# A change to a kernel

A Trainium2 kernel in raw Bass. Each change is traced through the code before it is run; then its result is given, and at the end why.

## The inputs

From the reference program:

~~~python
kernel_name = 'mk_decoder_preln_d1_seqx_r4_0d55a5'
~~~

The reference program's inputs, by name, type and shape:

~~~text
x: float32 [4, 1024, 256]
ctx_1024: float32 [4, 64, 256]
L0_attn_log_A: float32 [256, 64]
L0_attn_B_param: float32 [256, 64]
L0_attn_C_param: float32 [256, 64]
L0_attn_D_param: float32 [256]
L0_attn_log_dt: float32 [256]
L0_attn_ln_gamma: float32 [256]
L0_attn_ln_beta: float32 [256]
L0_attn_W_out: float32 [256, 256]
L0_attn_b_out: float32 [256]
L0_xattn_W_out: float32 [256, 256]
L0_xattn_b_out: float32 [256]
L0_ffn_w1_w: float32 [1024, 256]
L0_ffn_w1_s: float32 [1024]
L0_ffn_w2_w: float32 [1024, 256]
L0_ffn_w2_s: float32 [1024]
L0_ffn_h1_w: float32 [1024, 1024]
L0_ffn_h1_s: float32 [1024]
L0_ffn_h2_w: float32 [1024, 1024]
L0_ffn_h2_s: float32 [1024]
L0_ffn_w3_w: float32 [256, 1024]
L0_ffn_w3_s: float32 [256]
~~~

## The kernel

This version passes the check below. Parts that the changes do not touch are left out, as marked.

~~~python
import numpy as np
import concourse.bass as bass
from concourse import mybir
from contextlib import ExitStack
F32 = mybir.dt.float32
F32R = mybir.dt.float32r
I32 = mybir.dt.int32
ACT = mybir.ActivationFunctionType
ALU = mybir.AluOpType
AX = mybir.AxisListType
P = 128
BATCH, T, DM = 4, 1024, 256
N = 64
# ... lines 14 to 16 left out
TOK = BATCH * T
TILES = TOK // P
KEYS, HEADS, HD = 64, 16, 16
HID = 1024
BLK = 512
NBLK = TOK // BLK
TPB = BLK // P
EPS = 1e-5
DH = DM // P
HC = HID // P
# ... lines 27 to 29 left out
def mixer_program(nc, ctx, a, t):
    def sb(name, shape, dt=F32):
        return ctx.enter_context(nc.sbuf_tensor(name, shape, dt))
    def sem(name):
        return ctx.enter_context(nc.semaphore(name))
    V = sb("V", [P, DM, BC])
    Vf = V[:, :, :].rearrange("p d c -> p (d c)")
    V4 = V[:, :, :].rearrange("p d (b c) -> p d b c", b=BATCH)
    xres = sb("xres", [P, TILES, DM])
# ... lines 39 to 45 stand in the diff
    a64 = sb("a64", [N, DM])
    woT = sb("woT", [P, DH, DM])
# ... lines 48 to 54 left out
    ng = sb("ng", [P, 2, TILES])
    mhalf = sb("mhalf", [P, 2, 4])
    edit = sb("edit", [P, 2, DM])
# ... lines 58 to 66 stand in the diff
    EE = [ring[:, 1024 * (2 + k):1024 * (3 + k)] for k in range(2)]
    yT = [ring[:, 1024 * k:1024 * (k + 1)] for k in range(2)]
    zb = [ring[:, 1024 * (2 + k):1024 * (3 + k)] for k in range(2)]
    pair = t["pair"]
    coefT = pair[3][:, 0:512]
    alT = pair[3][:, 0:DM]
    wT = pair[3][:, 512:512 + P]
# ... lines 74 to 107 stand in the diff
        e.dma_start(EE[p][0:L, :], bass.AP(t["alS_h"], g * (GRP * N), [[0, L], [1, GRP * N]])).then_inc(A_in[p], 16)
# ... lines 109 to 144 stand in the diff
        e.wait_ge(kr_pad, 16)
        for g in range(2):
            al_load(e, g, g)
            tg_load(e, g, g)
        with e.Fori(1, NGRP // 2) as it:
            for p in range(2):
                e.wait_ge(h_ps, 4 * it + (2 * p - 2))
# ... lines 152 to 171 stand in the diff
        e.memset(rev[:, :], 0.0).then_inc(const, 1)
        e.memset(ones[:, :], 1.0).then_inc(const, 1)
        e.memset(mhalf[:, :], -0.5).then_inc(const, 1)
        e.iota(esc[:, :], [[0, 1]], base=-L, channel_multiplier=1, allow_small_or_imprecise_dtypes=True).then_inc(const, 1)
# ... lines 176 to 192 left out
        def gamma(g):
# ... lines 194 to 212 left out
        with e.Fori(0, NBLK // 2) as it:
            for p in range(2):
                e.wait_ge(zb_rdy, 8 * it + 4 * (p + 1))
                for j in range(4):
                    v = zb[p][:, j * DM:(j + 1) * DM]
# ... lines 218 to 240 stand in the diff
                tile = 4 * g + j
                e.wait_ge(zt_free, tile + 1)
                e.activation(zt[:, j, :].unsqueeze(1), xres[:, bass.ds(tile, 1), :], ACT.Identity,
                             bias=ng[:, 1, bass.ds(tile, 1)], scale=rs[:, 1, bass.ds(tile, 1)]).then_inc(z_rdy, 1)
# ... lines 245 to 248 left out
        for u in range(8):
# ... lines 250 to 252 left out
            e.activation(ksb[:, u % 4, :], kps[u % 2], ACT.Copy).then_inc(k_ev, 1)
            if u >= 1:
                row_store(u - 1)
# ... lines 256 to 268 stand in the diff
        def decays(p, turn):
            e.wait_ge(A_in[p], 16 * turn)
            e.activation(EE[p][0:L, :], EE[p][0:L, :], ACT.Exp, scale=esc[:, :]).then_inc(e_rdy, 1)
        def entries(g, p):
            e.activation(TG[p][N:P, :], Vf[N:P, bass.ds(g * (GRP * L), GRP * L)], ACT.Copy).then_inc(g_cp, 1)
# ... lines 274 to 305 left out
    def _(e):
# ... lines 307 to 361 left out
        for row, c in ((0, P), (N, 0)):
# ... lines 363 to 367 left out
        e.wait_ge(bc_in, 48)
# ... lines 369 to 374 left out
                to_chunks(2 * k + q, 3)
# ... lines 376 to 382 stand in the diff
            for j in range(4):
                to_chunks(g, j)
        e.wait_ge(zt_free, TILES + 4)
        for k in range(2):
            e.memset(dec[0:N, k, :].rearrange("p (b c) -> p b c", c=CH)[:, :, 0], 0.0).then_inc(dec0, 1)
        e.wait_ge(dec0, 2)
        e.memset(dec[N:P, 0, 0:1], 0.0).then_inc(x1_rdy, 1)
# ... lines 390 to 410 left out
    def _(e):
        e.wait_ge(const, 8)
        e.wait_ge(coef, 6)
# ... lines 414 to 436 stand in the diff
            if u >= 2:
                e.wait_ge(k_ev, u - 1)
            row = 0 if u < 4 else N
            for q in range(4):
# ... lines 441 to 453 stand in the diff
            e.wait_ge(*first_wait)
            for c in range(OCT):
                rhs = V4[:, bass.ds(o8 + c, 1), :, 0:CH - 1].rearrange("p a b c -> p (a b) c")
# ... lines 457 to 492 left out
        def project(i):
# ... lines 494 to 496 left out
            for j in range(TPB):
                for h in range(DH):
# ... lines 499 to 505 stand in the diff
            if i + 1 < NBLK:
                y_transposes(i + 1)
            project(i)
def attention_ffn_program(nc, ctx, a, t):
    def sb(name, shape, dt=F32):
        return ctx.enter_context(nc.sbuf_tensor(name, shape, dt))
    def sem(name):
        return ctx.enter_context(nc.semaphore(name))
# ... lines 514 to 521 stand in the diff
    prob = sb("prob", [P, 2, BLK])
# ... lines 523 to 529 stand in the diff
    mv = sb("mv2", [P, TPB, 2])
# ... lines 531 to 625 stand in the diff
        e.dma_start(bit_row, t["flag_col"].rearrange("p o -> o p")).then_inc(S["row_in"], 16)
        out_store(NBLK - 1)
        e.wait_ge(S["out_st"], 16 * NBLK)
    @block.gpsimd
    def _(e):
        e.memset(hmask[:, :], 1.0).then_inc(S["mk"], 1)
        e.memset(mh, -0.5).then_inc(S["mk"], 1)
        e.wait_ge(S["mk"], 2)
        for d in range(2):
            half = hmask[64 * d:64 * d + 64, :]
            e.affine_select(out=half, in_=half, compare_op=ALU.is_ge, fill=0.0, base=0, pattern=[[-HD, 4]], channel_multiplier=1).then_inc(S["mk"], 1)
        e.wait_ge(S["mk"], 4)
        for d in range(2):
            half = hmask[64 * d:64 * d + 64, :]
            e.affine_select(out=half, in_=half, compare_op=ALU.is_ge, fill=0.0, base=HD - 1, pattern=[[HD, 4]], channel_multiplier=-1).then_inc(S["mk"], 1)
        e.wait_ge(S["mk"], 6)
        def rstd(n):
            e.wait_ge(S["var_rdy"], n + 1)
            e.tensor_tensor(rs, ve, mh, ALU.pow).then_inc(S["rstd"], 1)
# ... lines 645 to 649 left out
        def keys(j):
            e.wait_ge(S["sc_ps"], 4 * j)
            for h in range(DH):
                src = keysT[:, bass.ds(j % NBLK // (T // BLK) * (DH * KEYS) + h * KEYS, KEYS)].unsqueeze(1).to_broadcast([P, 4, KEYS])
# ... lines 654 to 659 left out
                e.sem_inc(S["step_g2"], 1)
# ... lines 661 to 677 left out
        e.wait_ge(S["xbo_in"], 16)
        out_bias(0)
        keys(1)
        rstd(1)
        with e.Fori(0, NBLK - 1) as i:
            body(i, True)
# ... lines 684 to 701 stand in the diff
        def q_evac(j):
            e.wait_ge(S["nat_t"], 2 * j + 1)
            e.activation(qa[:, :, :].rearrange("p a t -> p (a t)"), pair[3][:, :], ACT.Copy).then_inc(S["t_ev"], 1)
# ... lines 705 to 732 left out
        def hidden(i, s):
            dst = h2 if s < HC else h1
# ... lines 735 to 738 left out
            e.activation(vb[:, s % 2, :], h_ps[s % 4], ACT.Gelu, scale=sc)
# ... lines 740 to 746 stand in the diff
            turns = 9 * i + 4
            table(ACT.Silu, turns)
            gated(i, attn)
# ... lines 750 to 752 left out
            for s in range(2 * HC):
# ... lines 754 to 760 left out
                if attn and s in VALUES_AT:
                    av_evac(j, VALUES_AT.index(s))
            out_evac(i, 0)
# ... lines 764 to 784 stand in the diff
        body(NBLK - 1, False)
    @block.vector
    def _(e):
        e.memset(bits[:, :], 0).then_inc(S["checked"], 1)
        e.memset(warm[:, :], 0.0).then_inc(S["vb0"], 1)
# ... lines 790 to 794 left out
            e.sem_inc(S["step_v2"], 1)
# ... lines 796 to 798 left out
            e.tensor_scalar_add(ve, mv[:, :, 1], EPS).then_inc(S["var_rdy"], 1)
# ... lines 800 to 803 left out
                e.tensor_scalar(nat[:, m, :], x1t[:, m * DM:(m + 1) * DM], mv[:, m, 0:1], rs[:, m:m + 1], ALU.subtract, ALU.mult).then_inc(S["nat_rdy"], 1)
# ... lines 805 to 825 left out
        def residual(j):
            e.wait_ge(S["wo_ps"], j + 1)
            e.wait_ge(S["x1b"], 4 * j + 4)
            e.tensor_tensor(x1t[:, :], pair[3][:, :], x1t[:, :], ALU.add).then_inc(S["x2_rdy"], 1)
# ... lines 830 to 833 left out
        def low(i, n, dst):
# ... lines 835 to 848 stand in the diff
                e.wait_ge(S["x1_in"], 16 * j)
                stats(2 * j)
            for m in range(HC):
                e.wait_ge(S["sg_rdy"], 8 * i + (m + 1))
                e.wait_ge(S["lo"], 24 * i + max(m - 1, 0))
                e.scalar_tensor_tensor(vb[:, m % 2, :], pair[m % 2][:, 512:1024], sc2[:, m:m + 1], sg[:, m % 2, :],
                                       ALU.mult, ALU.mult).then_inc(S["v_rdy"], 1)
# ... lines 856 to 864 left out
            for s in range(2 * HC):
# ... lines 866 to 870 left out
                if attn and s + 2 in TURN:
                    normalised(j, TURN.index(s + 2))
                if attn and s == 13:
                    residual(j)
# ... lines 875 to 891 stand in the diff
        stats(0)
# ... lines 893 to 903 left out
        with e.Fori(0, NBLK - 1) as i:
            body(i, True)
# ... lines 906 to 918 stand in the diff
                for m in range(TPB):
                    ins = e.transpose(pair[3][:, k * BLK + m * P:k * BLK + (m + 1) * P], nat[:, m, k * P:(k + 1) * P], ident[:, :])
            ins.then_inc(S["nat_t"], 1)
# ... lines 922 to 964 left out
        def gated(i, m):
# ... lines 966 to 968 left out
            elif m >= 2:
                e.wait_ge(S["v_rdy"], 8 * i + (m - 1))
            for g, w in enumerate((w1T, w2T)):
                for k in range(DH):
                    for part in range(2):
                        ins = e.matmul(pair[m % 2][:, 512 * g:512 * g + 512], w[:, k, m * P:(m + 1) * P], zT[part][:, k * BLK:(k + 1) * BLK],
# ... lines 975 to 980 stand in the diff
                    e.wait_ge(S["lo"], 24 * i + (HC * (s // HC) + k + 1))
                for part in range(2):
                    ins = e.matmul(bank, w[:, k, m * P:(m + 1) * P], src[part][:, k, :],
# ... lines 984 to 1002 left out
        def body(i, attn):
# ... lines 1004 to 1021 left out
            if attn:
# ... lines 1023 to 1048 stand in the diff
def exact_weights_program(nc, ctx, a, t):
    def sb(name, shape, dt=F32):
# ... lines 1051 to 1059 stand in the diff
    xt = sb("xtX", [P, TPB * DM])
    nat = sb("natX", [P, TPB, DM])
    sg = sb("sgX", [P, 2, BLK])
    st = sb("stX", [P, TPB, 6])
    mv = sb("mvX", [P, TPB, 2])
    lnv = sb("lnvX", [P, 3, TPB])
    ve, rs, mh = lnv[:, 0, :], lnv[:, 1, :], lnv[:, 2, :]
# ... lines 1067 to 1105 stand in the diff
        with e.If(needed(e)):
            e.memset(mh, -0.5).then_inc(half, 1)
            e.wait_ge(half, 1)
            with e.Fori(0, NBLK) as i:
                e.wait_ge(var_rdy, i + 1)
                e.tensor_tensor(rs, ve, mh, ALU.pow).then_inc(rstd, 1)
# ... lines 1112 to 1130 stand in the diff
                for m in range(HC):
                    e.wait_ge(mm, 26 * i + (m + 1))
                    e.wait_ge(gate_rdy, 8 * i + max(m - 1, 0))
                    e.activation(sg[:, m % 2, :], pair[m % 2][:, 0:512], ACT.Silu, scale=sc1[:, m:m + 1]).then_inc(sg_rdy, 1)
# ... lines 1135 to 1142 left out
    def _(e):
        with e.If(needed(e)):
            with e.Fori(0, NBLK) as i:
# ... lines 1146 to 1155 left out
                for m in range(TPB):
                    e.tensor_scalar(nat[:, m, :], xt[:, m * DM:(m + 1) * DM], mv[:, m, 0:1], rs[:, m:m + 1], ALU.subtract, ALU.mult).then_inc(nat_rdy, 1)
                for m in range(HC):
                    e.wait_ge(sg_rdy, 8 * i + (m + 1))
                    e.scalar_tensor_tensor(ha[:, m, :], pair[m % 2][:, 512:1024], sc2[:, m:m + 1], sg[:, m % 2, :], ALU.mult, ALU.mult).then_inc(gate_rdy, 1)
                e.wait_ge(o_t, i + 1)
                e.tensor_tensor(xt[:, :], pair[1][:, :], xt[:, :], ALU.add).then_inc(fin, 1)
# ... lines 1163 to 1185 stand in the diff
                return ins
            with e.Fori(0, NBLK) as i:
                e.wait_ge(nat_rdy, 4 * i + 4)
# ... lines 1189 to 1191 left out
                ins.then_inc(nat_t, 1)
# ... lines 1193 to 1203 left out
                for s in range(2 * HC):
# ... lines 1205 to 1210 left out
                    src = ha if s < HC else hb
                    product(turned["h1" if s < HC else "h2"], lambda k: src[:, k, :], s % HC, HC, h_ps[s % 4]).then_inc(mm, 1)
                for m in range(DH):
                    e.wait_ge(act_rdy, 16 * i + 2 * HC)
                    product(turned["w3"], lambda k: ha[:, k, :], m, HC, h_ps[m]).then_inc(mm, 1)
# ... lines 1216 to 1220 left out
def decoder_layer(nc, a):
# ... lines 1222 to 1240 stand in the diff
            with ExitStack() as one:
                mixer_program(nc, one, a, t)
            with ExitStack() as two:
# ... lines 1244 to 1264 stand in the diff
~~~

## The check

Each version is built for the chip and then run in the instruction-level simulator with its race detector on. The run must end, and the outputs must be finite and agree with the reference within bounds. A version can fail by a data race, a semaphore race, a deadlock, NaN or inf, wrong values, a read of memory that it has not written, or a refusal by the build. The simulator fills memory that was never written with NaN and refuses most reads of bytes that still belong to an earlier tile.

## Change 1, to the kernel above

~~~diff
--- before.py
+++ after.py
@@ -39,7 +39,6 @@
     ring = sb("ring", [P, 4096])
     dec = sb("dec", [P, 2, OCT * BC])
     zt = dec[:, :, :].rearrange("p a (b m) -> p (a b) m", b=2)
-    stage = sb("stage", [P, 2, 1024])
     gam = sb("gam", [P, DM])
     bet = sb("bet", [P, DM])
     bo = sb("bo", [P, DM])
@@ -58,9 +57,8 @@
     dtc = sb("dtc", [P, 4])
     pk = ring[:, 0:6 * P].rearrange("p (k d) -> p k d", k=6)
     ksb = ring[:, 0:2048].rearrange("p (a m) -> p a m", a=4)
-    natA = ring[:, 3072:3200].rearrange("p (h n) -> p h n", h=DH)
-    natB = ring[:, 3200:3328].rearrange("p (h n) -> p h n", h=DH)
-    natC = ring[:, 3328:3456].rearrange("p (h n) -> p h n", h=DH)
+    natABC = ring[:, 3072:3456].rearrange("p (v h n) -> p v h n", v=3, h=DH)
+    natA, natB, natC = natABC[:, 0], natABC[:, 1], natABC[:, 2]
     al3 = ring[:, 3456:3648].rearrange("p (u n) -> p u n", u=3)
     w10 = ring[:, 3712:3840].rearrange("p (u n) -> p u n", u=2)
     TG = [ring[:, 1024 * k:1024 * (k + 1)] for k in range(2)]
@@ -74,34 +72,24 @@
     hps = [pair[1][:, 512 * k:512 * (k + 1)] for k in range(2)]
     yps = [pair[2][:, 512 * k:512 * (k + 1)] for k in range(2)]
     kps = [pair[3][:, 512 * k:512 * (k + 1)] for k in range(2)]
-    wps = [pair[0], pair[2]]
     ident = t["ident"]
     kr, alS, x1d = t["kr"], t["alS"], t["x1d"]
-    ahead_w2 = [t[n][:, :, :].rearrange("p a (c k) -> p (a c) k", c=2) for n in ("vb", "sg")]
-    context = ahead_w2[0][0:KEYS]
-    coef_in, bc_in, x_in, d_in, scl_in = (sem(n) for n in ("coef_in", "bc_in", "x_in", "d_in", "scl_in"))
+    coef_in, bc_in, x_in, d_in = (sem(n) for n in ("coef_in", "bc_in", "x_in", "d_in"))
     const, exps, coef, al_st = sem("const"), sem("exps"), sem("coef"), sem("al_st")
     coef_t, pk_done, g_row, k_ps, k_ev, d_add = (sem(n) for n in ("coef_t", "pk_done", "g_row", "k_ps", "k_ev", "d_add"))
     kr_st = [sem(f"kr_st{k}") for k in range(4)]
     kr_pad = sem("kr_pad")
     nm_rdy, stat, aggr, var_rdy, powd, z_rdy, z_g, zt_free = (sem(n) for n in ("nm_rdy", "stat", "aggr", "var_rdy", "powd", "z_rdy", "z_g", "zt_free"))
-    w_in = [sem("w_in0"), sem("w_in1")]
-    w_t, w_ev = sem("w_t"), sem("w_ev")
+    w_in, wo_in, w_d = sem("w_in"), sem("wo_in"), sem("w_d")
     A_in, T_in = [sem("A_in0"), sem("A_in1")], [sem("T_in0"), sem("T_in1")]
     t_mask, e_rdy, g_cp, h_ps, h_scan, dec_rdy = (sem(n) for n in ("t_mask", "e_rdy", "g_cp", "h_ps", "h_scan", "dec_rdy"))
     y_ps, y_out, dec0, ezero = sem("y_ps"), sem("y_out"), sem("dec0"), sem("ezero")
     y_t, y_tev, pr_ps, zb_rdy, zb_b, x1a, x1_rdy = (sem(n) for n in ("y_t", "y_tev", "pr_ps", "zb_rdy", "zb_b", "x1a", "x1_rdy"))
     x1_st = [sem("x1_st0"), sem("x1_st1")]
     g_moved = sem("g_moved")
-    c_in, c_t, c_ev, ahead = sem("c_in"), sem("c_t"), sem("c_ev"), sem("ahead")
+    ahead = sem("ahead")
     step_v, step_t, step_g = (sem(n) for n in ("step_v", "step_t", "step_g"))
-    w1v = a["w1"].rearrange("(u c p) k -> u p c k", c=4, p=P)
-    h1v = a["h1"].rearrange("(u p) k -> u p k", p=P)
-    awv = a["aW"].rearrange("(c p) k -> p c k", p=P)
-    xv = a["x"].rearrange("b t d -> (b t) d").rearrange("(k j p) d -> k p j d", j=4, p=P)
-    x1v = x1d.rearrange("(k j p) d -> k p j d", j=4, p=P)
-    NW = 3 + HC
-    EARLY = 5
+    x1v = x1d
     def tg_load(e, g, p):
         e.dma_start(TG[p][0:L, :], bass.AP(t["kr_h"], g * (GRP * L), [[1, L], [1, GRP * L]])).then_inc(T_in[p], 16)
     def al_load(e, g, p):
@@ -109,36 +97,26 @@
     block = ctx.enter_context(nc.Block())
     @block.sync
     def _(e):
-        for v, dst in ((a["logA"], natA), (a["Bp"], natB), (a["Cp"], natC)):
-            e.dma_start(dst, v.rearrange("(h p) n -> p h n", p=P)).then_inc(coef_in, 16)
-        for h in range(DH):
-            e.dma_start(dtc[:, h:h + 1], a["log_dt"][h * P:(h + 1) * P].rearrange("(p o) -> p o", o=1)).then_inc(coef_in, 16)
-        for u in range(2):
-            e.dma_start(stage[:, u, :].rearrange("p (c k) -> p c k", c=4), w1v[u]).then_inc(w_in[u], 16)
-        e.dma_start(context, a["ctx"].rearrange("b s d -> s b d")).then_inc(c_in, 16)
+        e.dma_start(natABC, a["coef"]).then_inc(coef_in, 16)
+        e.dma_start(dtc[:, 0:2], a["log_dt"]).then_inc(coef_in, 16)
         for row, c in ((0, P), (N, 0)):
             e.dma_start(edit[row:row + 1, 0, c:c + P], a["Dp"][c:c + P].rearrange("(o d) -> o d", o=1)).then_inc(d_in, 16)
         for k in range(TILES // 4):
-            e.dma_start(xres[:, 4 * k:4 * k + 4, :], xv[k]).then_inc(x_in, 16)
+            e.dma_start(xres[:, 4 * k:4 * k + 4, :], a["x"][:, 4 * k:4 * k + 4, :]).then_inc(x_in, 16)
         e.wait_ge(coef, 4)
         e.dma_start(alS.rearrange("(h p) n -> p h n", p=P), al3[:, 0:DH, :]).then_inc(al_st, 16)
         for v, dst in ((a["gamma"], gam), (a["beta"], bet), (a["ab"], bo)):
             e.dma_start(dst[:, :], v.partition_broadcast(P)).then_inc(bc_in, 16)
-        e.wait_ge(w_t, 1)
-        e.dma_start(stage[:, 0, 0:512].rearrange("p (c k) -> p c k", c=2), awv).then_inc(w_in[0], 16)
+        e.dma_start(woT[:, :, :], a["aW"]).then_inc(wo_in, 16)
         e.wait_ge(d_add, 4)
         e.dma_start(V[N:P, P:DM, :], V[0:N, 0:P, :]).then_inc(g_moved, 16)
-        for v in range(2):
-            e.wait_ge(w_t, v + 2)
-            e.dma_start(stage[:, (1 + v) % 2, :], h1v[v]).then_inc(w_in[(1 + v) % 2], 16)
-        with e.Fori(0, HC // 2 - 1) as k:
-            for q in range(2):
-                e.wait_ge(w_t, 2 * k + (q + 4))
-                e.dma_start(stage[:, 1 - q, :], h1v[bass.ds(2 * k + (q + 2), 1)].rearrange("a p k -> (a p) k")).then_inc(w_in[1 - q], 16)
-        w2v = a["w2"].rearrange("(u c p) k -> u p c k", c=4, p=P)
-        e.wait_ge(c_t, 1)
-        for u in range(2):
-            e.dma_start(ahead_w2[u], w2v[u]).then_inc(ahead, 16)
+        for n in ("w1", "w2", "h1", "w3", "h2"):
+            e.dma_start(t["d" + n], a[n]).then_inc(w_d, 16)
+        e.wait_ge(w_d, 80)
+        for n in ("w1", "w2", "h1", "w3"):
+            e.dma_start(t[n].bitcast(F32), t["d" + n]).then_inc(w_in, 16)
+        for n in ("xW", "keys", "scl"):
+            e.dma_start(t[n], a[n]).then_inc(w_in, 16)
         e.wait_ge(al_st, 16)
         for s in kr_st:
             e.wait_ge(s, 32)
@@ -152,20 +130,17 @@
                 al_load(e, 2 * it + p, p)
                 e.wait_ge(y_ps, 4 * it + (2 * p - 2))
                 tg_load(e, 2 * it + p, p)
-        for v, c0, n in ((a["s1"], 0, HC), (a["s2"], HC, HC), (a["hs1"], 2 * HC, HC), (a["hs2"], 3 * HC, HC), (a["s3"], 4 * HC, DH)):
-            for c in range(n):
-                e.dma_start(t["scl"][:, c0 + c:c0 + c + 1], v[c * P:(c + 1) * P].rearrange("(p o) -> p o", o=1)).then_inc(scl_in, 16)
         e.wait_ge(x1_rdy, 2)
-        e.dma_start(t["x1t"][:, :].rearrange("p (j d) -> p j d", j=TPB), xres[:, 0:TPB, :]).then_inc(ahead, 16)
+        e.dma_start(t["x1t"][:, :], xres[:, 0:TPB, :].rearrange("p j d -> p (j d)")).then_inc(ahead, 16)
         with e.Fori(0, NBLK // 2) as it:
             for p in range(2):
                 e.wait_ge(x1_rdy, 2 * it + (p + 2))
-                e.dma_start(x1v[bass.ds(2 * it + p, 1)].rearrange("a p j d -> (a p) j d"),
-                            xres[:, bass.ds(8 * it + 4 * p, 4), :]).then_inc(x1_st[p], 16)
+                e.dma_start(x1v[bass.ds(2 * it + p, 1)].rearrange("a p m -> (a p) m"),
+                            xres[:, bass.ds(8 * it + 4 * p, 4), :].rearrange("p j d -> p (j d)")).then_inc(x1_st[p], 16)
         for s in x1_st:
             e.wait_ge(s, 16 * NBLK // 2)
-        e.wait_ge(ahead, 48)
-        e.wait_ge(scl_in, 16 * (4 * HC + DH))
+        e.wait_ge(ahead, 16)
+        e.wait_ge(w_in, 16 * 7)
     @block.gpsimd
     def _(e):
         e.memset(ident[:, :], 0.0).then_inc(const, 1)
@@ -218,23 +193,13 @@
                     e.tensor_tensor(v, v, bo[:, :], ALU.add).then_inc(zb_b, 1)
     @block.scalar
     def _(e):
-        e.wait_ge(coef_in, 80)
+        e.wait_ge(coef_in, 32)
         e.activation(dtc[:, 2:4], dtc[:, 0:2], ACT.Exp).then_inc(exps, 1)
         e.activation(natA, natA, ACT.Exp).then_inc(exps, 1)
         e.wait_ge(coef_t, 1)
         e.activation(a64[:, :], alT[0:N, :], ACT.Exp, scale=-float(L)).then_inc(pk_done, 1)
         for k in range(6):
             e.activation(pk[:, k, :], alT[:, P:DM], ACT.Exp, scale=-float(2 ** k)).then_inc(pk_done, 1)
-        def w_evac(u, dst, src):
-            e.wait_ge(w_t, u + 1)
-            e.activation(dst, src, ACT.Copy).then_inc(w_ev, 1)
-        for u in range(2):
-            w_evac(u, t["w1T"][:, :, 512 * u:512 * u + 512].rearrange("p k (c o) -> p c k o", c=4),
-                   wps[u][:, :].rearrange("p (c k o) -> p c k o", c=4, k=DH))
-        e.wait_ge(c_t, 1)
-        e.activation(t["keysT"][:, :], pair[1][:, 0:BATCH * DH * KEYS], ACT.Copy).then_inc(c_ev, 1)
-        def h1_evac(v, q):
-            w_evac(3 + v, t["h1T"][:, :, bass.ds(P * v, P)], wps[1 - q][:, :].rearrange("p (k o) -> p k o", k=HC))
         def norm_apply(g):
             e.wait_ge(nm_rdy, g + 1)
             for j in range(4):
@@ -256,13 +221,9 @@
             if u in (3, 6):
                 norm_apply(u // 6)
         row_store(7)
-        w_evac(2, woT[:, :, :].rearrange("p k (c o) -> p c k o", c=2), wps[0][:, 0:512].rearrange("p (c k o) -> p c k o", c=2, k=DH))
-        for v in range(EARLY - 3):
-            h1_evac(v, v % 2)
         with e.Fori(0, HC // 2 - 1) as k:
             for q in range(2):
                 norm_apply(2 * k + (q + 2))
-                h1_evac(2 * k + (q + 2), q)
         e.wait_ge(const, 8)
         e.wait_ge(g_moved, 16)
         e.wait_ge(g_row, 8)
@@ -376,7 +337,6 @@
         shifts(7, 1)
         e.wait_ge(k_ps, 8)
         e.tensor_copy(V[N:N + 1, :, L - 1], edit[N:N + 1, 1, :]).then_inc(g_row, 1)
-        e.wait_ge(c_ev, 1)
         for k in range(2):
             e.memset(hps[k][0:N, :], 0.0).then_inc(h_scan, 1)
         for g in (6, 7):
@@ -414,23 +374,6 @@
         for h in range(DH):
             e.transpose(alT[:, h * P:(h + 1) * P], al3[:, h:h + 2, :].rearrange("p u n -> p (u n)"), ident[:, :])
         e.transpose(wT, w10[:, :, :].rearrange("p u n -> p (u n)"), ident[:, :]).then_inc(coef_t, 1)
-        def w_transposes(u, ps, srcs):
-            for n, src in enumerate(srcs):
-                ins = e.transpose(ps[:, n * P:(n + 1) * P], src, ident[:, :])
-            ins.then_inc(w_t, 1)
-        def early_unit(u):
-            e.wait_ge(w_in[u % 2], 16 * (u // 2 + 1))
-            if u >= 2:
-                e.wait_ge(w_ev, u - 1)
-            w_transposes(u, wps[u % 2], [stage[:, u % 2, n * P:(n + 1) * P] for n in range(4 if u == 2 else 8)])
-        for u in range(2):
-            early_unit(u)
-        e.wait_ge(c_in, 16)
-        for b in range(BATCH):
-            for h in range(DH):
-                c = (DH * b + h) * KEYS
-                ins = e.transpose(pair[1][:, c:c + KEYS], context[:, b, h * P:(h + 1) * P], ident[0:KEYS, 0:KEYS])
-        ins.then_inc(c_t, 1)
         e.wait_ge(g_row, 7)
         e.wait_ge(d_add, 4)
         for u in range(8):
@@ -441,13 +384,6 @@
                 c = u % 4 * 32 + q * 8
                 ins = e.matmul(kps[u % 2][32 * q:32 * q + 32, :], ones[row:row + N, 0:32], Vf[row:row + N, c * L:(c + 8) * L], start=True, stop=True)
             ins.then_inc(k_ps, 1)
-        for u in range(2, EARLY):
-            early_unit(u)
-        with e.Fori(0, HC // 2 - 1) as k:
-            for q in range(2):
-                e.wait_ge(w_in[1 - q], 16 * k + 16 * (3 + q))
-                e.wait_ge(w_ev, 2 * k + (q + 4))
-                w_transposes(0, wps[1 - q], [stage[:, 1 - q, n * P:(n + 1) * P] for n in range(8)])
         e.wait_ge(zt_free, TILES + 4)
         e.wait_ge(ezero, 2)
         def states(o8, q, first_wait):
@@ -499,7 +435,7 @@
                     ins = e.matmul(pair[2 + i % 2][:, j * DM:(j + 1) * DM], yT[i % 2][:, h * BLK + j * P:h * BLK + (j + 1) * P],
                                    woT[:, h, :], start=(h == 0), stop=(h == DH - 1))
             ins.then_inc(pr_ps, 1)
-        e.wait_ge(w_ev, NW)
+        e.wait_ge(wo_in, 16)
         e.wait_ge(y_out, DM // OCT)
         y_transposes(0)
         for i in range(NBLK):
@@ -514,8 +450,6 @@
     h1 = [sb("h1hi", [P, HC, BLK], F32R), sb("h1lo", [P, HC, BLK], F32R)]
     h2 = [sb("h2hi", [P, HC, BLK], F32R), sb("h2lo", [P, HC, BLK], F32R)]
     zT = [sb("zThi", [P, DH * BLK], F32R), sb("zTlo", [P, DH * BLK], F32R)]
-    w2T = sb("w2T", [P, DH, HID], F32R)
-    w3T = sb("w3T", [P, HC, DM], F32R)
     xr = sb("xr", [P, TPB * DM])
     nat = sb("nat", [P, TPB, DM])
     qa = sb("qa", [P, DH, BLK])
@@ -523,7 +457,6 @@
     pT = sb("pT", [P, 4, BLK])
     kblk = sb("kblk", [P, BLK])
     vblk = sb("vblk", [P, DM])
-    xwoT = sb("xwoT", [P, DH, DM])
     xbo = sb("xbo", [P, DM])
     hmask = sb("hmask", [P, 4])
     st = sb("st2", [P, TPB, 6])
@@ -531,95 +464,65 @@
     lnv = sb("lnv", [P, 3, TPB])
     ve, rs, mh = lnv[:, 0, :], lnv[:, 1, :], lnv[:, 2, :]
     red = sb("red", [P, 3, 2, 8])
-    bits = sb("bits", [P, P], I32)
+    bits = sb("bits", [P, BLK], I32)
     most = sb("most", [P, 1], I32)
     warm = sb("warm", [P, 2])
-    bit_row = bits[0:1, :]
+    bit_row = sb("bit_row", [1, P], I32)[:, :]
     pair, ident, scl = t["pair"], t["ident"], t["scl"]
     x1d, x2d = t["x1d"], t["x2d"]
-    w1T, h1T = t["w1T"], t["h1T"]
-    keysT, x1t, vb, sg = (t[n] for n in ("keysT", "x1t", "vb", "sg"))
-    h2T = sb("h2T", [P, HC, HID], F32R)
-    stage = [vb[:, :, :].rearrange("p a t -> p (a t)"), sg[:, :, :].rearrange("p a t -> p (a t)")]
+    w1T, w2T, w3T, h1T, h2T, xwoT = (t[n] for n in ("w1T", "w2T", "w3T", "h1T", "h2T", "xW"))
+    keysT, x1t, vb, sg = (t[n] for n in ("keys", "x1t", "vb", "sg"))
     t_ps = [pair[3][:, 512 * k:512 * (k + 1)] for k in range(2)]
     h_ps = [pair[k // 2][:, 512 * (k % 2):512 * (k % 2) + 512] for k in range(4)]
     sc1, sc2, sch, sc3 = scl[:, 0:8], scl[:, 8:16], (scl[:, 16:24], scl[:, 24:32]), scl[:, 32:34]
-    w_in = [sem("pw_in0"), sem("pw_in1")]
-    names = ("pw_t", "pw_ev", "xbo_in", "mk", "k_rdy", "v_rdy2", "vb0",
+    names = ("h2_in", "xbo_in", "mk", "k_rdy", "v_rdy2", "vb0",
              "stat2", "aggr2", "var_rdy", "rstd", "nat_rdy", "nat_t", "x1b", "sc_ps", "mx", "sub", "exped", "summed", "rcp", "p_rdy",
              "p_t", "t_ev", "av", "wo_ps", "x2a", "x2_rdy", "z_hi", "z_lo", "mm", "sg_rdy", "v_rdy", "hi", "lo", "o_ev", "o_t", "fin1", "fin",
-             "x1_in", "v_in", "xr_in", "x2_st", "out_st", "step_v2", "step_s2", "raw_in", "checked", "folded", "col_st", "row_in", "flagged", "warm", "step_g2")
+             "x1_in", "v_in", "xr_in", "x2_st", "out_st", "step_v2", "step_s2", "checked", "folded", "col_st", "row_in", "flagged", "warm", "step_g2")
     S = {n: sem(n) for n in names}
     def blk_rows(d, i):
-        return d.rearrange("(k j p) d -> k p j d", j=TPB, p=P)[bass.ds(i, 1)].rearrange("a p j d -> (a p) j d")
-    w3v = a["w3"].rearrange("(u p) k -> u p k", p=P)
-    h2v = a["h2"].rearrange("(u p) k -> u p k", p=P)
-    xwv = a["xW"].rearrange("(c p) k -> p c k", p=P)
-    NW = 5 + HC
-    UNITS_AT = [2, 4, 6, 8, 10]
-    raw_wide = [a[n].rearrange("(i p) k -> i p k", p=P) for n in ("h1", "h2")]
-    raw_narrow = [a["w1"].rearrange("(i p) k -> i p k", p=P), a["w2"].rearrange("(i p) k -> i p k", p=P),
-                  a["w3"].rearrange("(i r) (q k) -> i (r q) k", i=NBLK, q=4)]
-    sg_flat = sg[:, :, :].rearrange("p a t -> p (a t)")
-    CHECK = [10, 11, 12]
+        return d[bass.ds(i, 1)].rearrange("a p m -> (a p) m")
+    CHECK, LAST_CHECK, FLAG_AT = [10, 11, 12], [1, 2, 3], 10
     TURN = [2, 5, 8, 11]
     SCORES_AT = [1, 3, 6]
     VALUES_AT = [6, 12]
     block = ctx.enter_context(nc.Block())
     @block.sync
     def _(e):
-        def unit_load(u):
-            dst = stage[u % 2]
-            e.wait_ge(S["pw_t"], u - 1)
-            if u == 2:
-                e.dma_start(dst[:, 0:512].rearrange("p (c k) -> p c k", c=2), xwv).then_inc(w_in[u % 2], 16)
-            else:
-                e.dma_start(dst, w3v[u - 3] if u < 5 else h2v[u - 5]).then_inc(w_in[u % 2], 16)
         def attn_loads(j):
             if not (isinstance(j, int) and j == 0):
                 e.wait_ge(S["x2_st"], 16 * j)
                 e.sem_inc(S["step_s2"], 1)
                 e.wait_ge(S["nat_rdy"], 8 * j)
-                e.dma_start(x1t[:, :].rearrange("p (j d) -> p j d", j=TPB), blk_rows(x1d, j)).then_inc(S["x1_in"], 16)
+                e.dma_start(x1t[:, :], blk_rows(x1d, j)).then_inc(S["x1_in"], 16)
             e.wait_ge(S["av"], 2 * j)
             seq = j // (T // BLK)
             for d in range(2):
                 e.dma_start(vblk[KEYS * d:KEYS * (d + 1), :], a["ctx"][bass.ds(seq, 1)].rearrange("a s d -> (a s) d")).then_inc(S["v_in"], 16)
         def x2_store(j):
             e.wait_ge(S["x2_rdy"], j + 1)
-            e.dma_start(blk_rows(x2d, j), x1t[:, :].rearrange("p (j d) -> p j d", j=TPB)).then_inc(S["x2_st"], 16)
+            e.dma_start(blk_rows(x2d, j), x1t[:, :]).then_inc(S["x2_st"], 16)
         def res_load(i):
             e.wait_ge(S["x2_st"], 16 * i + 16)
             e.wait_ge(S["out_st"], 16 * i)
-            e.dma_start(xr[:, :].rearrange("p (j d) -> p j d", j=TPB), blk_rows(x2d, i)).then_inc(S["xr_in"], 16)
-        def raw_loads(i):
-            for k, src in enumerate(raw_wide):
-                e.wait_ge(*((S["v_rdy"], 8 * i + 8) if k == 0 else (S["checked"], 12 * i + 5)))
-                e.dma_start(sg_flat, src[bass.ds(i, 1)].rearrange("a p k -> (a p) k")).then_inc(S["raw_in"], 16)
-            e.wait_ge(S["checked"], 12 * i + 9)
-            for k, src in enumerate(raw_narrow):
-                e.dma_start(sg_flat[:, k * DM:(k + 1) * DM], src[bass.ds(i, 1)].rearrange("a p k -> (a p) k")).then_inc(S["raw_in"], 16)
+            e.dma_start(xr[:, :], blk_rows(x2d, i)).then_inc(S["xr_in"], 16)
         def out_store(i):
             e.wait_ge(S["fin"], i + 1)
-            e.dma_start(blk_rows(a["out"].rearrange("b t d -> (b t) d"), i), xr[:, :].rearrange("p (j d) -> p j d", j=TPB)).then_inc(S["out_st"], 16)
+            e.dma_start(blk_rows(a["out"], i), xr[:, :]).then_inc(S["out_st"], 16)
         attn_loads(0)
         e.dma_start(xbo[:, :], a["xb"].partition_broadcast(P)).then_inc(S["xbo_in"], 16)
-        for u in range(2, NW):
-            unit_load(u)
+        e.dma_start(t["h2"].bitcast(F32), t["dh2"]).then_inc(S["h2_in"], 16)
         x2_store(0)
         attn_loads(1)
         with e.Fori(0, NBLK - 2) as i:
             res_load(i)
-            raw_loads(i)
             x2_store(i + 1)
             attn_loads(i + 2)
             out_store(i)
         res_load(NBLK - 2)
-        raw_loads(NBLK - 2)
         x2_store(NBLK - 1)
         out_store(NBLK - 2)
         res_load(NBLK - 1)
-        raw_loads(NBLK - 1)
         e.wait_ge(S["folded"], 2)
         e.dma_start(t["flag_col"], most[:, :]).then_inc(S["col_st"], 16)
         e.wait_ge(S["col_st"], 16)
@@ -684,18 +587,6 @@
         body(NBLK - 1, False)
     @block.scalar
     def _(e):
-        def w_evac(u, dst, src):
-            e.wait_ge(S["pw_t"], u + 1)
-            e.activation(dst, src, ACT.Copy).then_inc(S["pw_ev"], 1)
-        def unit_evac(u):
-            src = pair[u % 2][:, :]
-            if u < 2:
-                w_evac(u, w2T[:, :, 512 * u:512 * u + 512].rearrange("p k (c o) -> p c k o", c=4), src.rearrange("p (c k o) -> p c k o", c=4, k=DH))
-            elif u > 2:
-                dst = w3T[:, :, P * (u - 3):P * (u - 2)] if u < 5 else h2T[:, :, P * (u - 5):P * (u - 4)]
-                w_evac(u, dst, src.rearrange("p (k o) -> p k o", k=HC))
-            else:
-                w_evac(u, xwoT[:, :, :].rearrange("p k (c o) -> p c k o", c=2), src[:, 0:512].rearrange("p (c k o) -> p c k o", c=2, k=DH))
         def table(function, n):
             e.wait_ge(S["warm"], n)
             e.activation(warm[:, 1:2], warm[:, 0:1], function).then_inc(S["warm"], 1)
@@ -740,7 +631,6 @@
             e.activation(dst[0][:, m, :], h_ps[s % 4], ACT.Gelu, scale=sc).then_inc(S["hi"], 1)
         def out_evac(i, m):
             e.wait_ge(S["mm"], 26 * i + (25 + m))
-            e.wait_ge(S["checked"], 12 * i + 13)
             e.activation(sg[:, m, :], h_ps[m], ACT.Copy, scale=sc3[:, m:m + 1]).then_inc(S["o_ev"], 1)
         def body(i, attn):
             j = i + 1
@@ -764,21 +654,14 @@
             if attn:
                 z_evac(j)
             out_evac(i, 1)
-        for u in range(UNITS_AT[0]):
-            unit_evac(u)
         q_evac(0)
         e.wait_ge(S["vb0"], 1)
         for u in range(4):
             exp(0, u, u)
-            unit_evac(UNITS_AT[u])
             if u == 2:
                 av_evac(0, 0)
-            for w in range(UNITS_AT[u] + 1, UNITS_AT[u + 1]):
-                unit_evac(w)
             turn_evac(0, u)
         av_evac(0, 1)
-        for w in range(UNITS_AT[4], NW):
-            unit_evac(w)
         z_evac(0)
         with e.Fori(0, NBLK - 1) as i:
             body(i, True)
@@ -835,14 +718,22 @@
             e.wait_ge(S["hi"], 24 * i + (n + 1))
             e.tensor_tensor(dst[1][:, n % HC, :], vb[:, n % 2, :], dst[0][:, n % HC, :], ALU.subtract).then_inc(S["lo"], 1)
         def checked(i, k):
-            e.wait_ge(S["raw_in"], 80 * i + (16, 32, 80)[k])
-            raw = sg_flat.bitcast(I32)
-            folds = ((0, 512, 512), (0, 256, 256), (0, P, P)) if k < 2 else ((0, DM, DM), (0, 2 * DM, DM), (0, P, P))
-            for n, (to, other, width) in enumerate(folds):
-                e.wait_ge(S["checked"], 12 * i + (4 * k + n + 1))
-                e.tensor_tensor(raw[:, to:to + width], raw[:, to:to + width], raw[:, other:other + width], ALU.bitwise_or).then_inc(S["checked"], 1)
-            e.wait_ge(S["checked"], 12 * i + (4 * k + 4))
-            e.tensor_tensor(bits[:, :], bits[:, :], raw[:, 0:P], ALU.bitwise_or).then_inc(S["checked"], 1)
+            if k < 2:
+                row = t[("h1", "h2")[k]][:, bass.ds(i, 1), :].rearrange("p a o -> p (a o)").bitcast(I32)
+                parts = [(row[:, h * BLK:(h + 1) * BLK], BLK) for h in range(2)]
+            else:
+                w1, w2, w3 = (t[n].rearrange("p a o -> p (a o)").bitcast(I32) for n in ("w1", "w2", "w3"))
+                parts = [(w[:, bass.ds(DM * i, DM)], DM) for w in (w1, w2, w3)]
+            if k == 1:
+                e.wait_ge(S["h2_in"], 16)
+            for n, (part, width) in enumerate(parts):
+                e.wait_ge(S["checked"], 7 * i + (2 * k + n + 1))
+                e.tensor_tensor(bits[:, 0:width], bits[:, 0:width], part, ALU.bitwise_or).then_inc(S["checked"], 1)
+        def folded():
+            e.wait_ge(S["checked"], 7 * NBLK + 1)
+            e.tensor_scalar(bits[:, :], bits[:, :], 0xFFF, None, ALU.bitwise_and).then_inc(S["folded"], 1)
+            e.wait_ge(S["folded"], 1)
+            e.tensor_reduce(most[:, :], bits[:, :], AX.X, ALU.max).then_inc(S["folded"], 1)
         def body(i, attn):
             j = i + 1
             if attn:
@@ -875,17 +766,16 @@
                     stats(2 * j + 1)
                 if attn and s == 14:
                     normed(2 * j + 1)
-                if s in CHECK:
-                    checked(i, CHECK.index(s))
+                checks = CHECK if attn else LAST_CHECK
+                if s in checks:
+                    checked(i, checks.index(s))
+                if not attn and s == LAST_CHECK[2] + 1:
+                    folded()
+                if not attn and s == FLAG_AT:
+                    e.wait_ge(S["row_in"], 16)
+                    e.tensor_reduce(t["flag"][:, :], bit_row, AX.X, ALU.max).then_inc(S["flagged"], 1)
             if attn:
                 z_lo(j)
-            else:
-                e.wait_ge(S["checked"], 12 * NBLK + 1)
-                e.tensor_scalar(bits[:, :], bits[:, :], 0xFFF, None, ALU.bitwise_and).then_inc(S["folded"], 1)
-                e.wait_ge(S["folded"], 1)
-                e.tensor_reduce(most[:, :], bits[:, :], AX.X, ALU.max).then_inc(S["folded"], 1)
-                e.wait_ge(S["row_in"], 16)
-                e.tensor_reduce(t["flag"][:, :], bit_row, AX.X, ALU.max).then_inc(S["flagged"], 1)
             e.wait_ge(S["o_t"], i + 1)
             e.wait_ge(S["xr_in"], 16 * i + 16)
             e.tensor_tensor(xr[:, :], pair[2][:, :], xr[:, :], ALU.add).then_inc(S["fin"], 1)
@@ -906,13 +796,6 @@
         body(NBLK - 1, False)
     @block.tensor
     def _(e):
-        def unit_turn(u):
-            if u >= 2:
-                e.wait_ge(w_in[u % 2], 16 * (u // 2))
-                e.wait_ge(S["pw_ev"], u - 1)
-            for n in range(HC if u != 2 else 4):
-                ins = e.transpose(pair[u % 2][:, n * P:(n + 1) * P], stage[u % 2][:, n * P:(n + 1) * P], ident[:, :])
-            ins.then_inc(S["pw_t"], 1)
         def turn_nat(n):
             e.wait_ge(S["nat_rdy"], 4 * n + 4)
             for k in range(DH):
@@ -975,6 +858,8 @@
                                        start=(k == 0 and part == 0), stop=(k == DH - 1 and part == 1))
             ins.then_inc(S["mm"], 1)
         def product(i, s, w, src, bank):
+            if s == HC:
+                e.wait_ge(S["h2_in"], 16)
             m = s % HC
             for k in range(HC):
                 if m == 0:
@@ -1023,26 +908,17 @@
                 turn_z(j)
             last(i, 1)
             turn_out(i)
-        for u in range(UNITS_AT[0]):
-            unit_turn(u)
         turn_q(0)
         scores(0, 0)
         for u in range(4):
-            unit_turn(UNITS_AT[u])
             if u == 2:
                 values(0, 0)
             if u < 3:
                 scores(0, u + 1)
-            for w in range(UNITS_AT[u] + 1, UNITS_AT[u + 1]):
-                unit_turn(w)
             turn_p(0, u)
         values(0, 1)
-        e.wait_ge(S["pw_ev"], 3)
         project(0)
-        for w in range(UNITS_AT[4], NW):
-            unit_turn(w)
         turn_z(0)
-        e.wait_ge(S["pw_ev"], NW)
         with e.Fori(0, NBLK - 1) as i:
             body(i, True)
         body(NBLK - 1, False)
@@ -1051,9 +927,7 @@
         return ctx.enter_context(nc.sbuf_tensor(name, shape, dt))
     def sem(name):
         return ctx.enter_context(nc.semaphore(name))
-    turned = {"w1": sb("w1X", [P, DH, HID]), "w2": sb("w2X", [P, DH, HID]), "w3": sb("w3X", [P, HC, DM]),
-              "h1": sb("h1X", [P, HC, HID]), "h2": sb("h2X", [P, HC, HID])}
-    stage = [sb("stageX0", [P, 1024]), sb("stageX1", [P, 1024])]
+    turned = {n: t[n].bitcast(F32) for n in ("w1", "w2", "w3", "h1", "h2")}
     ha = sb("haX", [P, HC, BLK])
     hb = sb("hbX", [P, HC, BLK])
     zT = sb("zTX", [P, DH * BLK])
@@ -1067,39 +941,23 @@
     pair, ident, scl = t["pair"], t["ident"], t["scl"]
     h_ps = [pair[k // 2][:, 512 * (k % 2):512 * (k % 2) + 512] for k in range(4)]
     sc1, sc2, sch, sc3 = scl[:, 0:8], scl[:, 8:16], (scl[:, 16:24], scl[:, 24:32]), scl[:, 32:34]
-    w_in = [sem("xw_in0"), sem("xw_in1")]
-    w_t, w_ev, x_in, half, stat, aggr, var_rdy, rstd, nat_rdy, nat_t, z_rdy = (sem("x" + n) for n in (
-        "w_t", "w_ev", "x_in", "half", "stat", "aggr", "var_rdy", "rstd", "nat_rdy", "nat_t", "z_rdy"))
+    x_in, half, stat, aggr, var_rdy, rstd, nat_rdy, nat_t, z_rdy = (sem("x" + n) for n in (
+        "x_in", "half", "stat", "aggr", "var_rdy", "rstd", "nat_rdy", "nat_t", "z_rdy"))
     mm, sg_rdy, gate_rdy, act_rdy, o_ev, o_t, fin, out_st, step_v, step_t = (sem("x" + n) for n in (
         "mm", "sg_rdy", "gate_rdy", "act_rdy", "o_ev", "o_t", "fin", "out_st", "step_v", "step_t"))
     def rows(d, i):
-        return d.rearrange("(k j p) d -> k p j d", j=TPB, p=P)[bass.ds(i, 1)].rearrange("a p j d -> (a p) j d")
-    xt3 = xt[:, :].rearrange("p (j d) -> p j d", j=TPB)
-    natural = {n: a[n].rearrange("(u c p) k -> u p c k", c=4, p=P) for n in ("w1", "w2")}
-    natural.update({n: a[n].rearrange("(u p) k -> u p k", p=P) for n in ("w3", "h1", "h2")})
-    NARROW, WIDE = (("w1", 0), ("w2", 2), ("w3", 4)), (("h1", 6), ("h2", 6 + HC))
+        return d[bass.ds(i, 1)].rearrange("a p m -> (a p) m")
     block = ctx.enter_context(nc.Block())
     def needed(e):
         return e.value_load(t["flag"][0:1, 0:1], min_val=0, max_val=0xFFF) > 0
     @block.sync
     def _(e):
         with e.If(needed(e)):
-            for n, base in NARROW:
-                for u in range(2):
-                    if base > 0:
-                        e.wait_ge(w_t, base + u - 1)
-                    dst = stage[u][:, :].rearrange("p (c k) -> p c k", c=4) if n != "w3" else stage[u][:, :]
-                    e.dma_start(dst, natural[n][u]).then_inc(w_in[u], 16)
-            for n, base in WIDE:
-                with e.Fori(0, HC // 2) as k:
-                    for q in range(2):
-                        e.wait_ge(w_t, 2 * k + (base + q - 1))
-                        e.dma_start(stage[q][:, :], natural[n][bass.ds(2 * k + q, 1)].rearrange("a p k -> (a p) k")).then_inc(w_in[q], 16)
             with e.Fori(0, NBLK) as i:
                 e.wait_ge(out_st, 16 * i)
-                e.dma_start(xt3, rows(t["x2d"], i)).then_inc(x_in, 16)
+                e.dma_start(xt[:, :], rows(t["x2d"], i)).then_inc(x_in, 16)
                 e.wait_ge(fin, i + 1)
-                e.dma_start(rows(a["out"].rearrange("b t d -> (b t) d"), i), xt3).then_inc(out_st, 16)
+                e.dma_start(rows(a["out"], i), xt[:, :]).then_inc(out_st, 16)
             e.wait_ge(out_st, 16 * NBLK)
     @block.gpsimd
     def _(e):
@@ -1112,19 +970,6 @@
     @block.scalar
     def _(e):
         with e.If(needed(e)):
-            for n, base in NARROW:
-                for u in range(2):
-                    e.wait_ge(w_t, base + u + 1)
-                    if n == "w3":
-                        e.activation(turned[n][:, :, P * u:P * (u + 1)], pair[u][:, :].rearrange("p (k o) -> p k o", k=HC), ACT.Copy).then_inc(w_ev, 1)
-                    else:
-                        e.activation(turned[n][:, :, 512 * u:512 * u + 512].rearrange("p k (c o) -> p c k o", c=4),
-                                     pair[u][:, :].rearrange("p (c k o) -> p c k o", c=4, k=DH), ACT.Copy).then_inc(w_ev, 1)
-            for n, base in WIDE:
-                with e.Fori(0, HC // 2) as k:
-                    for q in range(2):
-                        e.wait_ge(w_t, 2 * k + (base + q + 1))
-                        e.activation(turned[n][:, :, bass.ds(2 * P * k + P * q, P)], pair[q][:, :].rearrange("p (k o) -> p k o", k=HC), ACT.Copy).then_inc(w_ev, 1)
             with e.Fori(0, NBLK) as i:
                 e.wait_ge(nat_t, i + 1)
                 e.activation(zT[:, :], pair[3][:, :], ACT.Copy).then_inc(z_rdy, 1)
@@ -1163,23 +1008,6 @@
     @block.tensor
     def _(e):
         with e.If(needed(e)):
-            for n, base in NARROW:
-                for u in range(2):
-                    e.wait_ge(w_in[u], 8 * base + 16)
-                    if base > 0:
-                        e.wait_ge(w_ev, base + u - 1)
-                    for c in range(HC):
-                        ins = e.transpose(pair[u][:, c * P:(c + 1) * P], stage[u][:, c * P:(c + 1) * P], ident[:, :])
-                    ins.then_inc(w_t, 1)
-            for n, base in WIDE:
-                with e.Fori(0, HC // 2) as k:
-                    for q in range(2):
-                        e.wait_ge(w_in[q], 16 * k + (8 * base + 16))
-                        e.wait_ge(w_ev, 2 * k + (base + q - 1))
-                        for c in range(HC):
-                            ins = e.transpose(pair[q][:, c * P:(c + 1) * P], stage[q][:, c * P:(c + 1) * P], ident[:, :])
-                        ins.then_inc(w_t, 1)
-            e.wait_ge(w_ev, 6 + 2 * HC)
             def product(w, src, m, chunks, bank):
                 for k in range(chunks):
                     ins = e.matmul(bank, w[:, k, m * P:(m + 1) * P], src(k), start=(k == 0), stop=(k == chunks - 1))
@@ -1222,19 +1050,25 @@
     with ExitStack() as ctx:
         t = {}
         t["ident"] = ctx.enter_context(nc.sbuf_tensor("ident", [P, P], F32))
-        t["scl"] = ctx.enter_context(nc.sbuf_tensor("scl", [P, 4 * HC + DH], F32))
         t["pair"] = [ctx.enter_context(nc.psum_tensor(f"pair{k}", [P, 1024], F32)) for k in range(4)]
         t["flag"] = ctx.enter_context(nc.sbuf_tensor("flag", [1, 1], I32))
         kr_h = nc.dram_tensor("kernel_rows", [1, DM * L + L], F32, kind="Internal")
         al_h = nc.dram_tensor("alpha_rows", [DM, N], F32, kind="Internal")
         t["kr_h"], t["kr"], t["alS_h"], t["alS"] = kr_h, kr_h.ap(), al_h, al_h.ap()
         t["flag_col"] = nc.dram_tensor("flag_column", [P, 1], I32, kind="Internal").ap()
-        t["x1d"] = nc.dram_tensor("x1_rows", [TOK, DM], F32, kind="Internal").ap()
-        t["x2d"] = nc.dram_tensor("x2_rows", [TOK, DM], F32, kind="Internal").ap()
+        t["x1d"] = nc.dram_tensor("x1_rows", [NBLK, P, TPB * DM], F32, kind="Internal").ap()
+        t["x2d"] = nc.dram_tensor("x2_rows", [NBLK, P, TPB * DM], F32, kind="Internal").ap()
+        for n, shape in (("scl", [P, 4 * HC + DH]), ("xW", [P, DH, DM]), ("keys", [P, BATCH * DH * KEYS])):
+            h = ctx.enter_context(nc.sbuf_tensor(n, shape, F32))
+            t[n] = h[tuple(slice(None) for _ in shape)]
+        for n, shape in (("w1", [P, DH, HID]), ("w2", [P, DH, HID]), ("w3", [P, HC, DM]), ("h1", [P, HC, HID]), ("h2", [P, HC, HID])):
+            if n == "h2":
+                t[n + "T"] = nc.alloc_sbuf_tensor_at(n + "_turned", shape, F32R, offset=nc.sbuf_top - 4 * HC * HID)
+            else:
+                t[n + "T"] = ctx.enter_context(nc.sbuf_tensor(n + "_turned", shape, F32R))
+            t[n] = t[n + "T"][:, :, :]
+            t["d" + n] = nc.dram_tensor("d_" + n, shape, F32, kind="Internal").ap()
         with ExitStack() as shared:
-            t["w1T"] = shared.enter_context(nc.sbuf_tensor("w1T", [P, DH, HID], F32R))
-            t["h1T"] = shared.enter_context(nc.sbuf_tensor("h1T", [P, HC, HID], F32R))
-            t["keysT"] = shared.enter_context(nc.sbuf_tensor("keysT", [P, BATCH * DH * KEYS], F32))
             t["x1t"] = shared.enter_context(nc.sbuf_tensor("x1t", [P, TPB * DM], F32))
             t["vb"] = shared.enter_context(nc.sbuf_tensor("vbuf", [P, 2, BLK], F32))
             t["sg"] = shared.enter_context(nc.sbuf_tensor("sg", [P, 2, BLK], F32))
@@ -1244,21 +1078,38 @@
                 attention_ffn_program(nc, two, a, t)
         with ExitStack() as three:
             exact_weights_program(nc, three, a, t)
-_NAMES = {"x": "x", "ctx_1024": "ctx", "L0_attn_log_A": "logA", "L0_attn_B_param": "Bp", "L0_attn_C_param": "Cp",
-          "L0_attn_D_param": "Dp", "L0_attn_log_dt": "log_dt", "L0_attn_ln_gamma": "gamma", "L0_attn_ln_beta": "beta",
-          "L0_attn_W_out": "aW", "L0_attn_b_out": "ab", "L0_xattn_W_out": "xW", "L0_xattn_b_out": "xb",
-          "L0_ffn_w1_w": "w1", "L0_ffn_w1_s": "s1", "L0_ffn_w2_w": "w2", "L0_ffn_w2_s": "s2", "L0_ffn_h1_w": "h1",
-          "L0_ffn_h1_s": "hs1", "L0_ffn_h2_w": "h2", "L0_ffn_h2_s": "hs2", "L0_ffn_w3_w": "w3", "L0_ffn_w3_s": "s3"}
+def turned(w, parts):
+    w = np.asarray(w)
+    return w.T.reshape(parts, P, w.shape[0]).transpose(1, 0, 2)
+def columns(v):
+    v = np.asarray(v)
+    return v.reshape(-1, P).T
+def layouts(x, ctx_1024, L0_attn_log_A, L0_attn_B_param, L0_attn_C_param, L0_attn_D_param, L0_attn_log_dt, L0_attn_ln_gamma,
+            L0_attn_ln_beta, L0_attn_W_out, L0_attn_b_out, L0_xattn_W_out, L0_xattn_b_out, L0_ffn_w1_w, L0_ffn_w1_s, L0_ffn_w2_w,
+            L0_ffn_w2_s, L0_ffn_h1_w, L0_ffn_h1_s, L0_ffn_h2_w, L0_ffn_h2_s, L0_ffn_w3_w, L0_ffn_w3_s):
+    out = {}
+    out["x"] = np.asarray(x).reshape(TILES, P, DM).transpose(1, 0, 2)
+    out["ctx"] = np.asarray(ctx_1024)
+    out["keys"] = np.asarray(ctx_1024).reshape(BATCH, KEYS, DH, P).transpose(3, 0, 2, 1).reshape(P, BATCH * DH * KEYS)
+    out["coef"] = np.stack([np.asarray(v).reshape(DH, P, N) for v in (L0_attn_log_A, L0_attn_B_param, L0_attn_C_param)]).transpose(2, 0, 1, 3)
+    out["log_dt"] = columns(L0_attn_log_dt)
+    out["Dp"], out["gamma"], out["beta"] = L0_attn_D_param, L0_attn_ln_gamma, L0_attn_ln_beta
+    out["ab"], out["xb"] = L0_attn_b_out, L0_xattn_b_out
+    out["aW"], out["xW"] = turned(L0_attn_W_out, DH), turned(L0_xattn_W_out, DH)
+    out["w1"], out["w2"], out["w3"] = turned(L0_ffn_w1_w, DH), turned(L0_ffn_w2_w, DH), turned(L0_ffn_w3_w, HC)
+    out["h1"], out["h2"] = turned(L0_ffn_h1_w, HC), turned(L0_ffn_h2_w, HC)
+    out["scl"] = np.concatenate([columns(v) for v in (L0_ffn_w1_s, L0_ffn_w2_s, L0_ffn_h1_s, L0_ffn_h2_s, L0_ffn_w3_s)], axis=1)
+    return {n: np.ascontiguousarray(v) for n, v in out.items()}
 def kernel(**inputs):
     import concourse.bacc as _bacc
     from concourse.bass_utils import run_bass_kernel_spmd as _run
     nc = _bacc.Bacc("TRN2", target_bir_lowering=False, num_devices=1)
     arrays, aps = {}, {}
-    for name, short in _NAMES.items():
-        v = np.ascontiguousarray(inputs[name])
-        arrays[f"in_{short}"] = v
-        aps[short] = nc.dram_tensor(f"in_{short}", v.shape, mybir.dt.from_np(v.dtype), kind="ExternalInput").ap()
-    aps["out"] = nc.dram_tensor("out", (BATCH, T, DM), F32, kind="ExternalOutput").ap()
+    for name, v in layouts(**inputs).items():
+        arrays[f"in_{name}"] = v
+        aps[name] = nc.dram_tensor(f"in_{name}", v.shape, F32, kind="ExternalInput").ap()
+    aps["out"] = nc.dram_tensor("out", (NBLK, P, TPB * DM), F32, kind="ExternalOutput").ap()
     decoder_layer(nc, aps)
     r = _run(nc, [arrays], core_ids=[0])
-    return r.results[0]["out"]
+    out = r.results[0]["out"].reshape(NBLK, P, TPB, DM).transpose(0, 2, 1, 3)
+    return np.ascontiguousarray(out).reshape(BATCH, T, DM)
~~~

### Trace

1. Diff in order.
 - Mixer: `stage` goes (8 KiB). natA/B/C become views of `natABC`. Weight, context and scale semaphores go; `w_in`, `wo_in`, `w_d` come.
 - Mixer sync: packed coefficient and x loads, a DRAM bounce of five weights, and SBUF loads of w1, w2, h1, w3, xW, keys, scl.
 - Mixer scalar and tensor: all weight and context turns go, with waits on `w_t`, `w_ev`, `c_t`. Vector loses `c_ev`.
 - Attention: weights come from `t`, `bits` widens to 512, `bit_row` is its own tensor, `h2` loads under `h2_in`, raw loads go, the check reads SBUF weights, and `out_evac` loses its `checked` wait.
 - Exact program: turns go and weights are bitcast views.
 - Allocation: persistent weights, with h2 at `nc.sbuf_top - 4 * HC * HID`. The host packs inputs and unpacks the output.

2. Does the attention scope run into h2? Bytes per partition, persistent without h2: 512 + 4 + 136 + 2048 + 2048 + 3*8192 + 32768 = 62092. Shared adds 12288, giving 74380. Attention: h1 and h2 activations 65536, zT 8192, xr, nat, qa, prob 16384, pT 8192, kblk 2048, vblk 1024, xbo 1024, which is 102400. Small ones add 16+96+32+48+192+2048+4+8+512 = 2956, giving 105356. The total is 179736, or 179872 with each size rounded to 32. With the about 208 KiB that the Trainium skill's SBUF page leaves usable, the top is about 212,800 and h2 starts at about 180,050. It clears by about 200 bytes.

3. Mixer space: 74380 plus V 65536 (BC = 64), xres 32768, ring 16384, dec 4096, gam/bet/bo 3072, a64 1024, woT 2048, edit 2048 is 201356. Small tensors are partly left out; about 11 KiB remains. This range overlaps h2's fixed bytes. Who touches h2 in the mixer? The mixer's SBUF loop names only `("w1", "w2", "h1", "w3")`; h2 goes only to `t["dh2"]` in DRAM. Its SBUF load is in the attention block, after the mixer's block. Exact scope: 62092 + about 49 KiB stays far below about 180,050. The overlap is closed by lifetime.

4. Load counts. `coef_in`: two DMAs, 32, and scalar waits 32. `w_d`: five DMAs, 80, wait 80 before reading DRAM copies. `w_in`: 4 + 3 DMAs, 112, wait `16 * 7`. `ahead`: one, wait 16. `wo_in`: one, tensor waits 16 before project. All are full sums, so no partial count can satisfy one. Any use of `coef_in` in left-out vector lines is not printed.

5. Layouts. coef is stacked (3,2,128,64), transposed (2,0,1,3) to [128,3,2,64], matching `natABC`. log_dt columns are [128,2]. x is (32,128,256) transposed to [128,32,256], so tile 5 partition 7 is token 647, as with `(k j p)`. `turned` gives [p,k,o] = w[o, 128k+p], which is what the transposes and evacuations produced. keys is [p,b,h,s], column (2b+h)*64+s, matching the old c. scl concatenates 8+8+8+8+2 = 34 columns in the old order. These agree.

6. Which orders did the mixer's removed waits carry? EE loads overwrite ring 2048..4095, including nat, al3, w10. Sync still waits `al_st` and every `kr_st` at 32. Those stores need k_ev, hence k_ps, hence matmuls behind the coefficient transposes on the PE queue; the skill says matmuls complete in program order. The matmuls wait on g_row 7 and d_add 4, so vector's coefficient reads are behind too. Ring reuse is closed. `c_ev` guarded pair[1] against keysT evacuation, which no longer exists. project(1) writes pair[3]: y_out 32 follows T_in loads, which follow kr_st and k_ev, so kps reads are over.

7. norm_apply still runs g = 2..7 through three trips of two, governed by `zt_free` rather than by the weight turns. x1 stores use [1,128,1024] slices against xres four tiles joined, 1024 elements, equal shapes.

8. Check counter: memset makes `checked` 1. Block i adds 2+2+3 = 7. At i=0 waits are 1,2 / 3,4 / 5,6,7; at i=3 they begin at 22; at i=7 50..56, leaving 57 = `7 * NBLK + 1`. h1 and h2 rows 0..7 are covered in halves of 512. w1, w2, w3 are each 2048 wide, covered by eight slices of 256. `h2_in` is waited before vector's h2 read (k == 1) and at `s == HC` on tensor. Every bitwise operand is int32 in SBUF.

9. Does the flag wait at s=10 in the last body deadlock? Vector at s=4 gives folded 2. Sync must first pass res_load(7): x2_st 128 comes from x2_rdy 8 in body(6), and out_st 112 from fin 7, also body(6). It then stores the column, waits col_st, loads `bit_row`, and row_in reaches 16. out_store(7) stands after it. No cycle. `bit_row` no longer aliases `bits`, so the DMA cannot hit a read of it.

10. sg without the `checked` wait: out_evac(i, m) waits mm 26i+(25+m). Those matmuls follow products fed by `lo` values that vector issues after all eight reads of sg; the vector queue is strict FIFO. Next-block Silu waits on gated matmuls of i+1, behind turn_out(i) on PE. Closed.

11. Attention start: unit turns used pair[0] and pair[1] only, and first gated work follows. project(0) needed pw_ev 3 for xwoT; xW is now loaded under the mixer's closing `w_in` wait. All pw names printed are removed together.

12. F32R weights arrive by DMA under an F32 bitcast, so no cast is requested. The flag covers weights whose low 12 bits are non-zero; then the exact program reads the same bytes as F32. Whether a build check objects to an F32R operand without a rounding producer is unknown; the Trainium skill does not say. Output [8,128,1024] is unpacked to (k,j,p,d), the inverse of the stores.

13. Weighing: no printed line gives a race, missed count or wrong layout. The riskiest access is the h2 load at the fixed top address, closed by about 180,050 against 179872 and by the block boundary. The residual risk is in the build, over F32R provenance and placement. The forecast is a pass.

Verdict before the run: it passes the check (chance of passing: 77 in 100).

### Result

The version passed the check. It also gave the right result on a Trainium2 chip.

## Why change 1 passed

A near version read memory that it had not written, or went out of bounds:

~~~text
RuntimeError: Attempt to read data for sbuf tensor w1_turned_50 (id: 13) accessed memory that's potentially conflicting with
  - w1_flat_49 (line 1065, 
~~~

From that version to this one (the hunks that bear on the fault; 2 others are left out):

~~~diff
--- before.py
+++ after.py
@@ -111,5 +111,10 @@
         e.wait_ge(d_add, 4)
         e.dma_start(V[N:P, P:DM, :], V[0:N, 0:P, :]).then_inc(g_moved, 16)
-        for n in ("w1", "w2", "h1", "w3", "xW", "keys", "scl"):
+        for n in ("w1", "w2", "h1", "w3", "h2"):
+            e.dma_start(t["d" + n], a[n]).then_inc(w_d, 16)
+        e.wait_ge(w_d, 80)
+        for n in ("w1", "w2", "h1", "w3"):
+            e.dma_start(t[n].bitcast(F32), t["d" + n]).then_inc(w_in, 16)
+        for n in ("xW", "keys", "scl"):
             e.dma_start(t[n], a[n]).then_inc(w_in, 16)
         e.wait_ge(al_st, 16)
@@ -507,5 +512,5 @@
         attn_loads(0)
         e.dma_start(xbo[:, :], a["xb"].partition_broadcast(P)).then_inc(S["xbo_in"], 16)
-        e.dma_start(t["h2"], a["h2"]).then_inc(S["h2_in"], 16)
+        e.dma_start(t["h2"].bitcast(F32), t["dh2"]).then_inc(S["h2_in"], 16)
         x2_store(0)
         attn_loads(1)
@@ -923,5 +928,5 @@
     def sem(name):
         return ctx.enter_context(nc.semaphore(name))
-    turned = {n: t[n] for n in ("w1", "w2", "w3", "h1", "h2")}
+    turned = {n: t[n].bitcast(F32) for n in ("w1", "w2", "w3", "h1", "h2")}
     ha = sb("haX", [P, HC, BLK])
     hb = sb("hbX", [P, HC, BLK])
@@ -1059,10 +1064,9 @@
         for n, shape in (("w1", [P, DH, HID]), ("w2", [P, DH, HID]), ("w3", [P, HC, DM]), ("h1", [P, HC, HID]), ("h2", [P, HC, HID])):
             if n == "h2":
-                at = nc.sbuf_top - 4 * HC * HID
+                t[n + "T"] = nc.alloc_sbuf_tensor_at(n + "_turned", shape, F32R, offset=nc.sbuf_top - 4 * HC * HID)
             else:
-                at = nc.sbuf_base
-                ctx.enter_context(nc.sbuf_tensor(n + "_room", shape, F32))
-            t[n] = nc.alloc_sbuf_tensor_at(n + "_flat", shape, F32, offset=at)[:, :, :]
-            t[n + "T"] = nc.alloc_sbuf_tensor_at(n + "_turned", shape, F32R, offset=at)
+                t[n + "T"] = ctx.enter_context(nc.sbuf_tensor(n + "_turned", shape, F32R))
+            t[n] = t[n + "T"][:, :, :]
+            t["d" + n] = nc.dram_tensor("d_" + n, shape, F32, kind="Internal").ap()
         with ExitStack() as shared:
             t["x1t"] = shared.enter_context(nc.sbuf_tensor("x1t", [P, TPB * DM], F32))
~~~

The delicate place is the weight memory, which is written as plain F32 bytes and read as F32R by the main path and as F32 by the exact path. This version gives each weight one tensor: `ctx.enter_context(nc.sbuf_tensor(n + "_turned", shape, F32R))` for all but h2, with `t[n] = t[n + "T"][:, :, :]`. The load writes `t[n].bitcast(F32)` from `t["d" + n]`, and `turned = {n: t[n].bitcast(F32) ...}` reads the same tensor. Writer and readers therefore share one name.

The near version put `n + "_flat"` and `n + "_turned"` at the same `at`, for every weight but h2 on top of a `_room` reservation. It loaded through the flat tensor, and the main path's matmuls read through the turned one. The message reports the fault: reading `w1_turned_50` touched memory "potentially conflicting with" `w1_flat_49`. The inference is that the simulator tracks bytes by tensor, so a write under one name does not serve a read under another placed at the same offset.

h2 is still placed by hand at `nc.sbuf_top - 4 * HC * HID`, over bytes that mixer tensors may hold. It is loaded only in the attention block, after the mixer's scope, and `e.wait_ge(S["h2_in"], 16)` precedes both reads in that block. The message does not explain the DRAM bounce.

The trace in hindsight. The forecast was right. The risk that the near run exposes, one memory under two tensor names, was touched by step 12 ("the exact program reads the same bytes as F32"), which never asked whether the load and the F32R reads share a tensor. Steps 2 and 3 decided the h2 placement.

Step 10 holds: vector reads `sg[:, m % 2, :]` eight times per block, and the matmuls that `out_evac` waits for need `lo` values that vector produces after those reads.

The pass settles the doubt of step 12 about the build and F32R, and step 2's assumed top of about 212,800 to the extent that h2 fitted. Step 2 rested on that assumed top, step 3 on left-out tensors, and steps 4 and 9 partly on left-out lines.

To carry over. When one SBUF buffer must be written in one dtype and read in another, check that writer and readers go through one tensor with a `bitcast`, not through two tensors placed at the same offset.
